# A change to a kernel

A Trainium2 kernel in Tile for eight cores. Each change is traced through the code before it is run; then its result is given, and at the end why.

## The inputs

From the reference program:

~~~python
kernel_name = 'mk_early_fusion_d1_tok_img768_r4_0e612b'
~~~

The reference program's inputs, by name, type and shape, before any split over the cores:

~~~text
x: bfloat16 [32, 3, 224, 224]
txt: bfloat16 [32, 77, 192]
L0_tok_W: bfloat16 [192, 3, 16, 16]
L0_tok_b: bfloat16 [192]
L0_attn_dw_w: bfloat16 [192, 1, 9]
L0_attn_pw_w: bfloat16 [12, 16, 16]
L0_attn_pw_b: bfloat16 [192]
L0_attn_ak_w: bfloat16 [12, 9, 16]
L0_attn_ak_b: bfloat16 [108]
L0_attn_pt_w: bfloat16 [192, 192]
L0_attn_pt_b: bfloat16 [192]
L0_ffn_Wg: bfloat16 [192, 8]
L0_ffn_W1: bfloat16 [8, 192, 1024]
L0_ffn_W2: bfloat16 [8, 512, 192]
~~~

## The kernel

This version passes the check below. Parts that the changes do not touch are left out, as marked.

~~~python
import numpy as np
import ml_dtypes
import concourse.bass as bass
import concourse.tile as tile
from concourse import mybir
from concourse.libnrt import PhysicalAddress
from concourse.replica_groups import get_dma_mask_from_physical
from concourse.libnrt import logical_to_physical_core_id
BF = mybir.dt.bfloat16
F32 = mybir.dt.float32
U32 = mybir.dt.uint32
I32 = mybir.dt.int32
ALU = mybir.AluOpType
ACTF = mybir.ActivationFunctionType
AX = mybir.AxisListType
NB = 4
L = 333
D = 192
T = 111
NT = 3
H = 12
KK = 9
IPG = 16
E = 8
HF = 512
CAP = int(1.2 * 32 * L / E)
REG = 768
CH = 256
RW = 196
BIG = 1 << 20
W = 400
def input_shard_spec():
    c = ("core_a", "core_b", "hbm")
    return {"x": (c, None, None, None), "txt": (c, None, None)}
def _hilbert(p):
    n = 1 << p
    pts = np.zeros((n * n, 2), dtype=np.int32)
    for d in range(n * n):
# ... lines 39 to 51 left out
        pts[d] = (x, y)
    return pts
def _consts():
    c = {}
# ... lines 56 to 85 left out
    c["mk"] = mk
    val = np.zeros((128, 256), np.float32)
    val[0, 0:T] = 1
    val[0, 128:256] = 1
    c["val"] = val
    io = np.tile(np.arange(8, dtype=np.float32), (128, 1))
    z = np.zeros((128, 3 * 384), np.float32)
    z[0:98] = c["pm"]
    a = np.concatenate([si, mk, io], axis=1)
    b2 = np.concatenate([z, ut, val], axis=1)
    return (np.ascontiguousarray(a).astype(ml_dtypes.bfloat16),
            np.ascontiguousarray(b2).astype(ml_dtypes.bfloat16))
BIAS = [0.02 * i for i in range(40)]
class Plan:
    HOP = 0.15
    def __init__(self, slots):
        self.free = {}
        self.slots = {k: [0.0] * n for k, n in slots.items()}
        self.done = {}
        self.live = []
        self.table = "exp"
        self.banks = list(range(slots["mm"]))
        self.cur = None
        self.fill = None
    def take(self):
        k = self.banks.pop(0)
        self.cur["banks"].append(k)
        return k
    def start(self, it):
        op = it["next"]
        if op[0] == "wait":
            if any(k not in self.done for k in op[1]):
                return None
            return max([it["t"]] + [self.done[k] for k in op[1]])
        if op[0] == "acq":
            h = sorted(self.slots[op[1]])
            return None if len(h) < op[2] else max(it["t"], h[op[2] - 1])
        if op[0] == "lat":
            return it["t"]
        return max(it["t"] + self.HOP, self.free.get(op[0], 0.0))
    def step(self, it):
        t = self.start(it)
# ... lines 128 to 130 left out
        elif op[0] == "lat":
            t += op[1]
        elif op[0] != "wait":
            if op[0] == "PE" and self.fill:
                self.fill(t - self.free["PE"])
            t += op[1]
            if len(op) > 2 and op[2] != self.table:
                t += 1.3
                self.table = op[2]
# ... lines 140 to 142 left out
    def pull(self, it):
        self.cur = it
        while True:
            op = it["next"] = next(it["g"], None)
            if op is not None and op[0] == "rel":
                if op[1] == "mm":
                    self.banks += it["banks"]
                    it["banks"] = []
                self.slots[op[1]] += [it["t"]] * op[2]
            elif op is not None and op[0] == "done":
                self.done[op[1]] = it["t"] + (op[2] if len(op) > 2 else 0.0)
            else:
                return
    def add(self, *gens):
        for pr, g in gens:
            it = {"g": g, "t": 0.0, "pr": pr, "banks": []}
            self.pull(it)
            self.live.append(it)
    def run(self, until=lambda: False):
        while not until():
            self.live = [it for it in self.live if it["next"] is not None]
            if not self.live:
                return
            c = [(self.start(it), i) for i, it in enumerate(self.live)]
            i = min((t + self.live[i]["pr"], i) for t, i in c if t is not None)[1]
            self.step(self.live[i])
def kernel(tc: tile.TileContext, ins: dict, outs: list) -> None:
# ... lines 170 to 172 left out
    V, A, G, P, S = nc.vector, nc.scalar, nc.gpsimd, nc.tensor, nc.sync
# ... lines 174 to 186 left out
    er = np.tile(np.arange(8, dtype=np.float32) * REG, (128, 1))
# ... lines 188 to 192 left out
    xd = [nc.dram_tensor(f"xd{q}", [E * REG, RW], BF) for q in range(2)]
    yd = [nc.dram_tensor(f"yd{q}", [2 * L * 2, 192], BF) for q in range(2)]
    import contextlib
    with contextlib.ExitStack() as es:
# ... lines 197 to 200 left out
        fk = es.enter_context(tc.sbuf_pool(name="ffn", bufs=3))
        f6 = es.enter_context(tc.sbuf_pool(name="ffn6", bufs=6))
        f4 = es.enter_context(tc.sbuf_pool(name="ffn4", bufs=4))
# ... lines 204 to 207 left out
        def ct(name, shape, dt=BF):
            return cp.tile(shape, dt, name=name)
        big = ct("big", [128, 8 * NB * NT * 192])
        RV = big[:].rearrange("p (r f) -> p r f", r=8)
        X = [big[:, b * 3136:(b + 1) * 3136].rearrange("p (h w) -> p h w", h=14) for b in range(NB)]
        Wn = big[:, 12544:14080].rearrange("p (c f) -> p c f", c=2)
        Wp = big[:, 14080:15616].rearrange("p (c j o) -> p c j o", c=2, j=8)
        WT = big[0:96, 16128:18176].rearrange("p (j o) -> p j o", j=8)
# ... lines 216 to 219 left out
        ident = si[:, 8:136]
# ... lines 221 to 223 left out
        def load_x(b, sh, eng):
            for c in range(3):
                eng.dma_start(X[b][48 * sh + c * 16:48 * sh + c * 16 + 16, :, 0:224 - 8 * sh],
                              xin[b, c].rearrange("(ph py) w -> py ph w", py=16)[:, :, 8 * sh:224])
        def shift_x(b):
            flat = big[:, b * 3136:(b + 1) * 3136]
            S.dma_start(flat[48:96, 0:3128], flat[0:48, 8:3136])
# ... lines 231 to 263 left out
        akn = ct("akn", [108, 16])
        G.dma_start(akn[:], ins["L0_attn_ak_w"].rearrange("h k i -> (h k) i"))
        ptn = ct("ptn", [128, 2, 192])
        A.dma_start(ptn[:, 0, :], ins["L0_attn_pt_w"][0:128])
        A.dma_start(ptn[0:64, 1, :], ins["L0_attn_pt_w"][128:192])
        with nc.allow_non_contiguous_dma(reason="small"):
            G.dma_start(pwb[:, 0:1], pb[0:128])
# ... lines 271 to 273 left out
        akbr = ct("akbr", [1, 108])
        G.dma_start(akbr[:], ins["L0_attn_ak_b"].rearrange("(o a) -> o a", o=1))
        ptbr = ct("ptbr", [1, 192])
        G.dma_start(ptbr[:], ins["L0_attn_pt_b"].rearrange("(o a) -> o a", o=1))
        tkt = ct("tkt", [128, 2, NT, 2], I32)
        S.dma_start(tkt[:], dr_tk.rearrange("p (a t k) -> p a t k", a=2, t=NT))
# ... lines 280 to 282 left out
        rmask = ct("rmask", [1, 128], F32)
        S.dma_start(rmask[:], dr_mask[bass.ds(pid, 1), :])
        WG = ct("WG", [128, 2, 8])
        G.memset(WG[0:64, 1, :], 0.0)
        S.dma_start(WG[:, 0, :], ins["L0_ffn_Wg"][0:128])
        S.dma_start(WG[64:128, 1, :], ins["L0_ffn_Wg"][128:192])
        HB = [ct(f"HB{b}", [128, NT, 192]) for b in range(NB)]
        XT0 = [ct(f"XT0_{b}", [128, W]) for b in range(NB)]
        XT1 = [ct(f"XT1_{q}", [128, W]) for q in range(NB // 2)]
        XN = [ct(f"XN{b}", [128, 640]) for b in range(NB)]
        H2 = HB
        XK = [ct(f"XK{b}", [128, NT, 2, RW]) for b in range(NB)]
# ... lines 295 to 302 left out
            V.memset(XK[b][:, :, :, 194:196], 0.0)
            G.tensor_copy(XK[b][:, :, :, 192:194].bitcast(I32), tkt[:, b % 2].unsqueeze(3))
        OSB = ct("OSB", [128, NB, NT, 192])
        mh = ct("mh", [128, NT], F32)
        V.memset(mh[:], -0.5)
        TT = NB * NT
        OH = ct("OH", [128, TT, 16])
        WW = ct("WW", [128, TT, 2], F32)
        PS = ct("PS", [128, TT, 16], F32)
        DS = ct("DS", [128, TT, 2], U32)
        MM = [pmm.tile([128, 512], F32, name=f"mm{i}") for i in range(4)]
        turn = [0, 0]
        plan = Plan({"mm": 4, "tp": 2, "ff": 2, "img": 3, "exp": 6, "xg": 4, "act": 4, "xs": 8, "pr": 4})
        for m in MM:
            V.memset(m[:], 0.0)
        def warm(us):
            if us > 0.4 and plan.banks:
                for _ in range(int(0.6 * us / 0.067)):
                    P.matmul(MM[plan.banks[0]][:, 0:128], lhsT=zz[:], rhs=zz[:], start=True, stop=True)
        plan.fill = warm
        def bank():
            return MM[plan.take()][:]
        def bank2():
            return bank().rearrange("p (a f) -> p a f", a=2)
        SL = [ct(f"SL{i}", [128, 2, 256]) for i in range(3)]
        for t_ in SL:
            G.memset(t_[:], 0.0)
        CW = ct("CW", [128, 9, 2, 128])
        AK = ct("AK", [128, 3, 108])
        AKB = ct("AKB", [128, 108])
        PTW = ct("PTW", [128, 3, 192])
        PTB = ct("PTB", [128, 192])
# ... lines 335 to 342 left out
        CA = {}
# ... lines 344 to 347 left out
        ET = mybir.EngineType
        with tc.manual_schedule(engines={ET.PE, ET.DVE}):
            for s in range(2):
                V.tensor_copy(Wp[:, :, :, 48 * s:48 * s + 48],
                              Wn.rearrange("p c (r s j) -> p c s j r", s=2, j=8)[:, :, s])
            for _ in range(44):
                P.matmul(MM[0][:, 0:128], lhsT=zz[:], rhs=zz[:], start=True, stop=True)
            for c in range(2):
                for h in range(2):
                    tp = ptp.tile([128, 1024], BF, name="tp")
                    for i in range(4):
                        P.transpose(tp[0:96, i * 128:(i + 1) * 128], Wp[:, c, 4 * h + i, :], ident)
                    V.tensor_copy(WT[:, 4 * h:4 * h + 4, c * 128:(c + 1) * 128], tp[0:96, 0:512].rearrange("p (j o) -> p j o", j=4))
            V.tensor_copy(tokbf[:], tokb[:])
        W1 = ct("W1", [128, E, 1024])
        W1c = ct("W1c", [128, E, 512])
        W2 = ct("W2", [128, E, 4, 192])
        for e in range(E):
            S.dma_start(W1[:, e, :], ins["L0_ffn_W1"][e, 0:128, :])
            S.dma_start(W1c[0:64, e, :], ins["L0_ffn_W1"][e, 128:192, 512:1024])
            S.dma_start(W1c[64:128, e, :], ins["L0_ffn_W1"][e, 128:192, 0:512])
            S.dma_start(W2[:, e, :, :], ins["L0_ffn_W2"][e].rearrange("(j p) d -> p j d", p=128))
        xz = ct("xz", [128, 3, RW])
        G.memset(xz[:], 0.0)
        G.memset(xz[:, :, 192:194].bitcast(I32), BIG)
        for q in range(2):
            S.dma_start(xd[q][:, :].rearrange("(p i r) w -> p i (r w)", i=16, r=3),
                        xz[:].rearrange("p r w -> p (r w)").unsqueeze(1).to_broadcast([128, 16, 3 * RW]))
        def layernorm(src, out_, nm):
            yield "DVE", 1.23
            st = sk.tile([128, NT, 6], F32, name="st" + nm)
            mv = sk.tile([128, NT, 2], F32, name="mv" + nm)
            for t in range(NT):
# ... lines 381 to 383 left out
            rs = sk.tile([128, NT], F32, name="rs" + nm)
            rv = sk.tile([128, NT], F32, name="rv" + nm)
# ... lines 386 to 389 left out
            nb = sk.tile([128, NT], F32, name="nb" + nm)
            V.scalar_tensor_tensor(nb[:], mv[:, :, 0], -1.0, rs[:], ALU.mult, ALU.mult)
            yield "ACT", 1.3
            for t in range(NT):
                A.activation(out_(t), src[:, t, :], ACTF.Identity, bias=nb[:, t:t + 1], scale=rs[:, t:t + 1])
        def three():
            x0, x1 = bank2(), bank2()
            r = [x0[:, 0, 0:192], x0[:, 1, 0:192], x1[:, 0, 0:192]]
            return tuple(r) + (x0[:, :, 0:192],)
        def evac3(dst, src):
            A.copy(dst[:, 0:2], src[3])
            A.copy(dst[:, 2], src[2])
        def front(b):
            yT = wk.tile([128, 2, 196], BF, name="yT")
            yield "wait", [f"x{b}"]
            yield "acq", "ff", 1
            yield "PE", 1.75
            yps = pff.tile([128, 512], F32, name="ff")
            xv = X[b][0:96].rearrange("p h (w j) -> p j h w", j=16)
# ... lines 409 to 413 left out
            for c in range(2):
                A.activation(yT[:, c, :], yps[:, c * 196:(c + 1) * 196], ACTF.Identity, bias=tokbf[:, c:c + 1])
            yield "rel", "ff", 1
            yield "acq", "tp", 1
            yield "PE", 0.35
            tp = ptp.tile([128, 1024], BF, name="tp")
            tpv = tp[0:98, 0:384].rearrange("p (a d) -> p a d", a=2)
# ... lines 421 to 423 left out
            yb = wk.tile([98, 2, 192], BF, name="yb")
# ... lines 425 to 441 left out
            for src, dst, r0, r1 in ((0, XT0[b], 0, 128), (lo, XT1[b // 2], qq, qq + 64)):
                yield "acq", "tp", 1
                yield "PE", 0.2
                tp = ptp.tile([128, 1024], BF, name="tp")
# ... lines 446 to 452 left out
        def prep():
            yield "wait", ["small"]
            yield "DVE", 0.55
            V.tensor_tensor(bdT[:, 0, :].rearrange("p (h i) -> p h i", i=16),
# ... lines 457 to 463 left out
            tp = ptp.tile([128, 1024], BF, name="tp")
# ... lines 465 to 481 left out
        def prep2():
            yield "wait", ["small2"]
            yield "acq", "tp", 1
            yield "PE", 0.6
            tp = ptp.tile([128, 1024], BF, name="tp")
# ... lines 487 to 506 left out
            tp = ptp.tile([128, 1024], BF, name="tp")
# ... lines 508 to 521 left out
        def conv(q):
            ca = ca_[q] = {}
            yield "wait", [f"front{2 * q}", "prepc"]
            for key, xt in (((0, XT0[2 * q])), ((1, XT0[2 * q + 1])), ((2, XT1[q]))):
                if key == 1:
                    yield "wait", [f"front{2 * q + 1}"]
                yield "acq", "ff", 1
                yield "PE", 1.5
                cps = pff.tile([128, 512], F32, name="ff")
# ... lines 531 to 540 left out
        def attn(b):
            q, p = b // 2, b % 2
            yield "wait", [f"front{2 * q}", f"front{2 * q + 1}", "prep"]
            yield "acq", "img", 1
            yield "acq", "mm", 2
# ... lines 546 to 552 left out
            vs = wk.tile([128, NT, 192], BF, name="vs")
            yield "ACT", 0.6
            evac3(vs, vps)
            yield "rel", "mm", 2
            yield "wait", [f"conv{q}"]
            ca = ca_[q]
            yield "acq", "mm", 1
# ... lines 560 to 567 left out
            mx = sk.tile([128, NT, 12], F32, name="mx")
            yield "DVE", 0.94
            V.tensor_reduce(mx[:], kps[:, 0:324].rearrange("p (t k h) -> p t h k", k=9, h=12), AX.X, ALU.max)
            ks = wk.tile([128, NT, 9, 12], F32, name="ks")
            V.tensor_tensor(ks[:], kview, mx[:].unsqueeze(2).to_broadcast([128, NT, 9, 12]), ALU.subtract)
            ex = wk.tile([128, NT, 9, 12], BF, name="ex")
# ... lines 574 to 577 left out
            sm = sk.tile([128, NT, 12], F32, name="sm")
            V.tensor_reduce(sm[:], ex[:].rearrange("p t k h -> p t h k"), AX.X, ALU.add)
            rc = sk.tile([128, NT, 12], BF, name="rc")
            with nc.allow_low_precision(reason="softmax weights are bf16"):
                V.reciprocal(rc[:], sm[:])
            wt = wk.tile([128, NT, 9, 12], BF, name="wt")
# ... lines 584 to 592 left out
            ws = wk.tile([128, 9, NT, 12], BF, name="ws")
# ... lines 594 to 599 left out
            P.matmul(aps[3], lhsT=ident, rhs=HB[b][:, 0:2, :].rearrange("p t (h d) -> p t d h", d=16), start=True, stop=False)
            P.matmul(aps[2], lhsT=ident, rhs=HB[b][:, 2, :].rearrange("p (h d) -> p d h", d=16), start=True, stop=False)
            last = [max(x for x in range(9) if ((6 - x) % 3 == 2) == w) for w in (False, True)]
            for u in range(NT):
                yield "acq", "pr", 1
                yield "DVE", 0.97
                pr = pk.tile([128, 9, 16, 12], BF, name="pr")
                V.tensor_tensor(pr[:], vs[:, u, :].rearrange("p (d h) -> p d h", h=12).unsqueeze(1).to_broadcast([128, 9, 16, 12]),
                                ws[:, :, u, :].unsqueeze(2).to_broadcast([128, 9, 16, 12]), ALU.mult)
                yield "PE", 0.95
                for k in range(9):
                    t = (u - k + 4) % 3
                    s = (t + k - 4 - u) // 3
                    P.matmul(aps[t], lhsT=si[:, 8 + s:136 + s], rhs=pr[:, k, :, :], start=False, stop=(u == 2 and k == last[t == 2]))
                yield "rel", "pr", 1
            yield "ACT", 0.6
            A.copy(H2[b][:, 0:2].rearrange("p t (h d) -> p t d h", d=16), aps[3].rearrange("p t (d h) -> p t d h", h=12))
            A.copy(H2[b][:, 2].rearrange("p (h d) -> p d h", d=16), aps[2].rearrange("p (d h) -> p d h", h=12))
            yield "rel", "img", 1
            yield "rel", "mm", 2
            yield from layernorm(H2[b], lambda t: XK[b][:, t, 0, 0:192], "2")
            x2 = wk.tile([128, 2, NT, 128], BF, name="x2")
            for c in range(2):
                yield "acq", "tp", 1
                yield "PE", 0.2
                tp = ptp.tile([128, 1024], BF, name="tp")
                for t in range(NT):
                    P.transpose(tp[:, t * 128:t * 128 + 128], XK[b][:, t, 0, c * 64:c * 64 + 128], ident)
                yield "ACT", 0.38
                A.copy(x2[:, c, :, :], tp[:, 0:384].rearrange("p (t n) -> p t n", t=NT))
                yield "rel", "tp", 1
            yield "acq", "mm", 1
            yield "PE", 0.2
            lps = bank()
            for t in range(NT):
# ... lines 635 to 637 left out
            lg = sk.tile([128, NT, 8], F32, name="lg")
            V.tensor_copy(lg[:], lps[:, 0:24].rearrange("p (t e) -> p t e", t=NT))
            m8 = sk.tile([128, NT, 8], F32, name="m8")
            i8 = sk.tile([128, NT, 8], U32, name="i8")
            for t in range(NT):
                V.max(m8[:, t, :], lg[:, t, :])
            for t in range(NT):
                V.max_index(i8[:, t, :], m8[:, t, :], lg[:, t, :])
            ts = slice(b * NT, (b + 1) * NT)
            fi = sk.tile([128, NT, 2], F32, name="fi")
            V.tensor_tensor(WW[:, ts, 0], m8[:, :, 1], m8[:, :, 0], ALU.subtract)
            V.tensor_copy(fi[:], i8[:, :, 0:2])
            oh = OH[:, ts, :].rearrange("p t (k e) -> p t k e", k=2)
            V.tensor_tensor(oh, fi[:].unsqueeze(3).to_broadcast([128, NT, 2, 8]),
                            io8.unsqueeze(1).unsqueeze(1).to_broadcast([128, NT, 2, 8]), ALU.is_equal)
            yield "rel", "mm", 1
            yield "acq", "mm", 1
            yield "PE", 0.25
            pps = bank()
            def rep(tt, n):
                return OH[0:T, tt, :].unsqueeze(1).to_broadcast([T, n, 16])
            mms = [(ut[0:T, 0:128], rep(b * NT + u, NT), 0) for u in range(NT)]
            mms += [(ident[0:T], rep(b * NT + u, NT - 1 - u), u + 1) for u in range(NT - 1)]
            if p:
                mms += [(ut[0:T, 128:256], rep((b - 1) * NT + u, NT), 0) for u in range(NT)]
            for i, (l_, r_, t0) in enumerate(mms):
                P.matmul(pps[:, t0 * 16:48], lhsT=l_, rhs=r_, start=(i == 0), stop=(i == len(mms) - 1))
            yield "DVE", 1.25
            V.tensor_copy(PS[:, ts, :], pps[:, 0:48].rearrange("p (t f) -> p t f", t=NT))
            sp = sk.tile([128, NT, 8], F32, name="sp")
            V.tensor_tensor(sp[:], PS[:, ts, 0:8], PS[:, ts, 8:16], ALU.add)
            V.tensor_tensor(sp[:], sp[:], ert.unsqueeze(1).to_broadcast([128, NT, 8]), ALU.add)
            sq = sk.tile([128, NT, 2, 8], F32, name="sq")
            V.tensor_tensor(sq[:], oh, sp[:].unsqueeze(2).to_broadcast([128, NT, 2, 8]), ALU.mult)
            sd = sk.tile([128, NT, 2], F32, name="sd")
            V.tensor_reduce(sd[:], sq[:], AX.X, ALU.add)
            V.tensor_copy(DS[:, ts, :], sd[:])
            yield "rel", "mm", 1
            yield "done", f"route{b}"
            yield "DVE", 0.25
            V.tensor_copy(XK[b][:, :, 1, 0:192], XK[b][:, :, 0, 0:192])
            for t in range(NT):
                for k in range(2):
                    yield "POOL", 0.95
                    i_ = G.indirect_dma_start(
                        xd[q][:, :], bass.IndirectOffsetOnAxis(ap=DS[0:T, b * NT + t, k:k + 1], axis=0),
                        XK[b][0:T, t, k, :], None)
                    tc.declare_no_dep(i_.ins, group=f"xd{q}", reason="slots are distinct")
                    tc.add_to_no_dep_group(f"xd{q}", i_.ins)
            yield "done", f"disp{b}", 2.0
        XS = {}
        def loads(q):
            yield "wait", [f"disp{2 * q}", f"disp{2 * q + 1}"]
            for e in range(E):
                yield "acq", "xs", 1
                yield "SP", 0.6
                xs = XS[(q, e)] = xk.tile([128, 2, RW], BF, name="xs")
                S.dma_start(xs[:], xd[q][e * REG:e * REG + CH, :].rearrange("(p c) w -> p c w", c=2))
                yield "done", f"load{q}{e}", 2.3
        ET = mybir.EngineType
        def load_counts(engines, ap):
            return nc.values_load_multi_w_load_instructions(
                ap, engines=engines, min_val=0, max_val=2 * L, skip_runtime_bounds_check_because="counts of tokens")[1]
        CN = ct("CN", [128, 2, 8], F32)
        FL = ct("FL", [1, 2, 24], F32)
        FI = ct("FI", [1, 2, 24], F32)
        FM = ct("FM", [1, 2, 8], F32)
        FE = ct("FE", [1, 2, 8], F32)
        FN = ct("FN", [1, 4], F32)
        VT = ct("VT", [1, 2, 2, 8], I32)
        VN = ct("VN", [1, 4], I32)
        CM = ct("CM", [1, 2, 8], I32)
        def counts(q):
            yield "wait", [f"route{2 * q}", f"route{2 * q + 1}"]
            yield "acq", "mm", 1
            yield "PE", 0.4
            cps = bank()
            for k in range(2):
                for t in range(6):
                    P.matmul(cps[:, 0:8], lhsT=ut[0:T, 128:256], rhs=OH[0:T, 6 * q + t, 8 * k:8 * k + 8],
                             start=(k == 0 and t == 0), stop=(k == 1 and t == 5))
            yield "DVE", 0.8
            V.tensor_copy(CN[:, q, :], cps[:, 0:8])
            hf = sk.tile([1, 8], F32, name="hf")
            V.tensor_scalar(hf[:], CN[0:1, q, :], 0.5, 0.25, ALU.mult, ALU.add)
            V.tensor_scalar(hf[:], hf[:], 1.0, 128.0, ALU.max, ALU.min)
            V.tensor_copy(CM[:, q, :], hf[:])
            yield "rel", "mm", 1
            yield "done", f"cnt{q}"
        def shapes(q):
            yield "wait", [f"disp{2 * q + 1}", f"cnt{q}"]
            for eng, ty in ((P, ET.PE), (A, ET.Activation)):
                yield "PE" if eng is P else "ACT", 1.4
                c = 2 if eng is P else 4
                vals = load_counts([ty], CM[0:1, q, 0:8])
                for e in range(0, E, 4):
                    eng.move_shape([eng.shape_register(8 * q + e + i) for i in range(4)],
                                   [[(1, vals[e + i]), (128, c)] for i in range(4)])
            yield "done", f"shape{q}"
        def listing():
            yield "wait", ["cnt0", "cnt1"]
            yield "DVE", 1.3
            V.tensor_tensor(FL[:].rearrange("p q (e m) -> p q e m", m=3), CN[0:1].unsqueeze(3).to_broadcast([1, 2, 8, 3]),
                            ert_[0:1, 8:32].rearrange("p (e m) -> p e m", m=3).unsqueeze(1).to_broadcast([1, 2, 8, 3]), ALU.is_gt)
            V.tensor_tensor(FI[:], FL[:], ert_[0:1, 32:56].unsqueeze(1).to_broadcast([1, 2, 24]), ALU.mult)
            V.tensor_reduce(FN[:, 0:2], FL[:], AX.X, ALU.add)
            for q in range(2):
                V.max(FM[:, q, :], FI[:, q, :])
            V.tensor_tensor(FN[:, 2:3], FN[:, 0:1], FN[:, 1:2], ALU.add)
            V.tensor_scalar(FE[:], FM[:], 1.0 / 3.0, -0.5, ALU.mult, ALU.add)
            V.tensor_copy(VN[:, 0:3], FN[:, 0:3])
            V.tensor_scalar(FE[:], FE[:], 0.0, None, ALU.max)
            V.tensor_copy(VT[:, :, 0, :], FM[:])
            V.tensor_copy(VT[:, :, 1, :], FE[:])
            yield "done", "list"
            yield "wait", ["shape1"]
            yield "PE", 0.1
            yield "done", "branch"
        def expert(q, e):
            yield "wait", [f"load{q}{e}", f"shape{q}"]
            xs = XS[(q, e)]
            SHP, SHA = P.shape_register(8 * q + e), A.shape_register(8 * q + e)
            yield "acq", "exp", 1
            yield "acq", "xg", 1
            yield "acq", "tp", 1
            yield "PE", 0.3
            tx = ptp.tile([128, 2, 512], BF, name="tp")
            for c in range(2):
                P.transpose(tx[:, 0, c * 128:(c + 1) * 128], xs[:, c, 0:128], ident)
                for r in (0, 64):
                    P.transpose(tx[r:r + 64, 1, c * 128:(c + 1) * 128], xs[:, c, 128:192], ident)
            yield "ACT", 0.5
            xg = f4.tile([128, 2, 256], BF, name="xg")
            A.copy(xg[:], tx[:, :, 0:256])
            yield "rel", "tp", 1
            yield "acq", "act", 1
            act = f4.tile([128, 4, 256], BF, name="act")
            for j2 in range(2):
                yield "acq", "ff", 1
                yield "acq", "mm", 1
                yield "PE", 0.6
                gp = pff.tile([128, 2, 256], F32, name="ff")
                hp = bank2()
                pair = ((gp, 512, 0), (hp, 0, 64))
                def cols(ap):
                    return ap.rearrange("p (c n) -> p c n", c=2).shape_from_register(SHP)
                for i in range(2):
                    for dst, off, r in pair:
                        j = (2 * j2 + i) * 128
                        P.matmul(dst[:, i, :], W1c[r:r + 64, e, j:j + 128], xg[r:r + 64, 1, :], start=(i == 0), stop=False)
                for i in range(2):
                    for dst, off, r in pair:
                        j = off + (2 * j2 + i) * 128
                        P.matmul(cols(dst[:, i, :]), W1[:, e, j:j + 128], cols(xg[:, 0, :]), start=False, stop=(i == 1))
                yield "ACT", 0.31, "silu"
                turn[1] += 1
                sl = SL[turn[1] % 3]
                A.activation(sl[:].rearrange("p i (c n) -> p (i c) n", c=2).shape_from_register(SHA),
                             gp[:].rearrange("p i (c n) -> p (i c) n", c=2).shape_from_register(SHA), ACTF.Silu)
                yield "rel", "ff", 1
                yield "DVE", 0.6
                V.tensor_tensor(act[:, 2 * j2:2 * j2 + 2, :], hp, sl[:], ALU.mult)
                yield "rel", "mm", 1
            yield "rel", "xg", 1
            yield "acq", "mm", 1
            yield "PE", 0.78
            yp = bank2()
            for c in range(2):
                for j in range(4):
                    P.matmul(yp[:, c, 0:192], lhsT=act[:, j, c * 128:(c + 1) * 128], rhs=W2[:, e, j, :],
                             start=(j == 0), stop=(j == 3))
            yield "DVE", 0.47
            ys = f6.tile([128, 2, 192], BF, name="ys")
            V.tensor_copy(ys[:], yp[:, :, 0:192])
            yield "rel", "act", 1
            yield "rel", "mm", 1
            for c in range(2):
                yield "POOL", 0.95
                i_ = G.indirect_dma_start(
                    yd[q][:, :], bass.IndirectOffsetOnAxis(ap=xs[:, c, 192:194].bitcast(U32), axis=0),
                    ys[:, c, :], None, oob_is_err=False)
                tc.declare_no_dep(i_.ins, group=f"yd{q}", reason="rows are distinct")
                tc.add_to_no_dep_group(f"yd{q}", i_.ins)
            yield "rel", "exp", 1
            yield "rel", "xs", 1
            yield "done", f"exp{q}{e}", 2.0
        vx = ct("vx", [128, 2, RW])
        vg = ct("vg", [128, 3, 256])
        G.memset(vg[:], 0.0)
        va = ct("va", [128, 4, 256])
        vl = ct("vl", [128, 256])
        vy = ct("vy", [128, 2, 192])
        man = [ET.PE, ET.Activation, ET.DVE, ET.Pool]
        def load_int(ap, hi):
            return nc.values_load(ap, min_val=0, max_val=hi, skip_runtime_bounds_check_because="computed in range")
        def overflow():
            v = load_int(VN[0:1, 2:3], 10)
            B0, B1 = [MM[i] for i in plan.banks[:2]]
            with tc.If(v > 0):
                for q in range(2):
                    n = load_int(VN[0:1, q:q + 1], 5)
                    with tc.For_i(0, n) as i:
                        c_ = load_int(VT[0:1, q, 0, bass.ds(i, 1)], 23)
                        e = load_int(VT[0:1, q, 1, bass.ds(i, 1)], 7)
                        rows = bass.ds(c_ * CH, CH)
                        G.dma_start(vx[:], xd[q][rows, :].rearrange("(p c) w -> p c w", c=2))
                        tx = B0[:].bitcast(BF).rearrange("p (h f) -> p h f", h=2)
                        for c in range(2):
                            P.transpose(tx[:, 0, c * 128:(c + 1) * 128], vx[:, c, 0:128], ident)
                            for r in (0, 64):
                                P.transpose(tx[r:r + 64, 1, c * 128:(c + 1) * 128], vx[:, c, 128:192], ident)
                        A.copy(vg[:, 0, :], tx[:, 0, 0:256])
                        A.copy(vg[0:64, 1, :], tx[0:64, 1, 0:256])
                        A.copy(vg[64:128, 2, :], tx[64:128, 1, 0:256])
                        for j in range(4):
                            for dst, off, r in ((B0, 512, 1), (B1, 0, 2)):
                                P.matmul(dst[:, 0:256], lhsT=W1[:, bass.ds(e, 1), off + j * 128:off + (j + 1) * 128].rearrange("p a f -> p (a f)"),
                                         rhs=vg[:, 0, :], start=True, stop=False)
                                P.matmul(dst[:, 0:256], lhsT=W1c[:, bass.ds(e, 1), j * 128:(j + 1) * 128].rearrange("p a f -> p (a f)"),
                                         rhs=vg[:, r, :], start=False, stop=True)
                            A.activation(vl[:], B0[:, 0:256], ACTF.Silu)
                            V.tensor_tensor(va[:, j, :], B1[:, 0:256], vl[:], ALU.mult)
                        yp = B0[:].rearrange("p (c f) -> p c f", c=2)
                        for c in range(2):
                            for j in range(4):
                                P.matmul(yp[:, c, 0:192], lhsT=va[:, j, c * 128:(c + 1) * 128],
                                         rhs=W2[:, bass.ds(e, 1), j, :].rearrange("p a f -> p (a f)"),
                                         start=(j == 0), stop=(j == 3))
                        V.tensor_copy(vy[:], yp[:, :, 0:192])
                        for c in range(2):
                            G.indirect_dma_start(
                                yd[q][:, :], bass.IndirectOffsetOnAxis(ap=vx[:, c, 192:194].bitcast(U32), axis=0),
                                vy[:, c, :], None, oob_is_err=False)
        WE = ct("WE", [128, TT, 2], F32)
        onef = ct("onef", [1, 128], F32)
        G.memset(onef[:], 1.0)
        def capacity():
            yield "wait", ["cnt0", "cnt1"]
            yield "acq", "mm", 1
            yield "PE", 0.4
            cps_ = bank()
            for t in range(TT):
# ... lines 880 to 886 left out
            V.tensor_tensor(cnt[:], ch[0:1, 0, :], ch[0:1, 1, :], ALU.add)
            yield "rel", "mm", 1
            every = ct("every", [1, 8, 16], F32)
            yield "ACT", 0.25, "silu"
            th = ct("th", [128, TT], F32)
            A.activation(th[:], WW[:, :, 0], ACTF.Tanh, scale=0.5)
            yield "DVE", 0.15
            V.tensor_scalar(WE[:, :, 1], th[:], 0.5, 0.5, ALU.mult, ALU.add)
            V.tensor_scalar(WE[:, :, 0], th[:], -0.5, 0.5, ALU.mult, ALU.add)
            yield "wait", ["disp3"]
            yield "POOL", 1.0
            cc = ccs[0] = es.enter_context(tc.collective(replica_groups=[list(range(8))], shared_outs=[every[:], RV], sems=4))
# ... lines 899 to 902 left out
            em = ct("em", [1, 8, 16], F32)
            V.tensor_tensor(em[:], every[:], rmask[:].rearrange("p (r f) -> p r f", r=8), ALU.mult)
            bs = ct("bs", [1, 16], F32)
            V.tensor_reduce(bs[:], em[:].rearrange("p r f -> p f r"), AX.X, ALU.add)
            yield "acq", "mm", 1
            yield "PE", 0.1
            bps = bank()
            P.matmul(bps[:, 0:16], lhsT=onef[:], rhs=bs[:], start=True, stop=True)
            yield "DVE", 1.75
            base = ct("base", [128, 2, 16], F32)
# ... lines 913 to 915 left out
            V.tensor_tensor(pos[:].rearrange("p (a t) f -> p a t f", a=2), PS[:].rearrange("p (a t) f -> p a t f", a=2),
                            base[:].unsqueeze(2).to_broadcast([128, 2, 6, 16]), ALU.add)
            V.tensor_tensor(pos[:], pos[:], OH[:], ALU.mult)
            kp = ct("kp", [128, TT, 2], F32)
            V.tensor_reduce(kp[:], pos[:].rearrange("p t (k e) -> p t k e", k=2), AX.X, ALU.add)
# ... lines 921 to 925 left out
        def combine(b):
            q, p = b // 2, b % 2
            yield "wait", ["over"] + [f"exp{q}{e}" for e in range(E)]
            yield "SP", 0.4
            yy = pk.tile([128, 9, 16, 12], BF, name="pr")[:].rearrange("p a b c -> p (a b c)")[:, 0:1152].rearrange("p (t k d) -> p t k d", t=NT, k=2)
            S.dma_start(yy[0:T].rearrange("p t k d -> p (t k d)"),
                        yd[q][p * 2 * L:(p + 1) * 2 * L, :].rearrange("(p r) d -> p (r d)", p=T))
            yield "lat", 2.2
            yield "wait", ["cap"]
            ac = wk.tile([128, NT, 192], BF, name="ac")
            yield "ACT", 1.04
            for t in range(NT):
                A.activation(yy[0:T, t, 1, :], yy[0:T, t, 1, :], ACTF.Copy, scale=WE[0:T, b * NT + t, 1:2])
            yield "DVE", 1.1
            for t in range(NT):
                V.scalar_tensor_tensor(ac[0:T, t, :], yy[0:T, t, 0, :], WE[0:T, b * NT + t, 0:1], H2[b][0:T, t, :], ALU.mult, ALU.add)
            yield "DVE", 0.4
            V.tensor_tensor(OSB[0:T, b], ac[0:T], yy[0:T, :, 1, :], ALU.add)
            yield "done", f"comb{b}"
        ov = out.rearrange("(r b) (p t) d -> b p r (t d)", b=NB, t=NT)
        def arms(engines):
            for arm in tc.SwitchCoreId(engines, n=256):
                me = arm.logical % 8
                l0 = arm.logical - me
                yield arm, me, [logical_to_physical_core_id(l0 + r, arm.node_id_4) for r in range(8)]
        def send(arm, me, phys, sem, b0, b1):
            pa = PhysicalAddress.from_phys(phys[0], node_id=arm.node_id_4)
            ccs[0].remote_dma(RV[0:T, me, b0 * 576:b1 * 576], OSB[0:T, b0:b1].rearrange("p b t d -> p (b t d)"),
                          remote_sem=ccs[0].sems[sem], pid=pa.pnc, routing_id=pa.rid,
                          dma_engine_mask=get_dma_mask_from_physical(phys[me], phys[0]))
        def store(phys, sem, b0, b1):
            tot = 0
            for r in range(1, 8):
                tot += bin(get_dma_mask_from_physical(phys[r], phys[0])).count("1")
            for b in range(b0, b1):
                S.dma_start(ov[b, :, 0], OSB[0:T, b].rearrange("p t d -> p (t d)"))
            ccs[0].wait_inc(ccs[0].sems[sem], tot, acquire=[RV[:, :, b0 * 576:b1 * 576]])
            for b in range(b0, b1):
                S.dma_start(ov[b, :, 1:8], RV[0:T, 1:8, b * 576:(b + 1) * 576])
        Pool, SP = mybir.EngineType.Pool, mybir.EngineType.SP
        def stream(*gens):
            for g in gens:
                yield from g
        ET = mybir.EngineType
        plan.done.update(x0=18.0, x1=22.3, x2=26.5, x3=27.5, small=18.0, small2=22.0)
        plan.free.update(PE=17.9, ACT=20.0, DVE=18.5, POOL=25.0)
        with tc.manual_schedule(engines=set(man)):
            gens = [front(0), front(1), prep(), prep2(), conv(0), attn(0), attn(1), front(2), front(3), conv(1),
                    attn(2), attn(3), counts(0), shapes(0), loads(0), *[expert(0, e) for e in range(E)],
                    counts(1), shapes(1), listing(), capacity(), loads(1), *[expert(1, e) for e in range(E)],
                    combine(0), combine(1), combine(2), combine(3)]
            plan.add(*zip(BIAS, gens))
            plan.run(lambda: "branch" in plan.done and len(plan.banks) >= 2)
        overflow()
        plan.done["over"] = 0.0
        with tc.manual_schedule(engines=set(man)):
            plan.run(lambda: "comb1" in plan.done)
        for arm, me, phys in arms([Pool, SP]):
            if me:
                send(arm, me, phys, 0, 0, 2)
            else:
                ccs[0].wait_entry_barrier(synchronizes=[RV])
                store(phys, 0, 0, 2)
        with tc.manual_schedule(engines=set(man)):
            plan.run()
        for arm, me, phys in arms([Pool, SP]):
            if me:
                send(arm, me, phys, 1, 2, 3)
                send(arm, me, phys, 2, 3, 4)
# ... lines 995 to 998 left out
~~~

## The check

Each version is built for the chip and then run in the instruction-level simulator with its race detector on. The run must end, and the outputs must be finite and agree with the reference within bounds. A version can fail by a data race, a semaphore race, a deadlock, NaN or inf, wrong values, a read of memory that it has not written, or a refusal by the build. The simulator fills memory that was never written with NaN and refuses most reads of bytes that still belong to an earlier tile. Tile gives a tile its slot at its first write; tiles of one tag take their slots in the order in which the code first writes them, while other ready work may be reordered; a deadlock over slots is found when the kernel is built. The race detector takes semaphore waits and drains, with what follows from them, as order. Queue order serves between TensorE's matmuls and transposes, except in the row-tile case below; on another engine it does not order a compute instruction's write after an earlier compute instruction's read, whatever the distance. It also counts as data races, when nothing orders them, two engines on one PSUM bank and 32-partition quadrant, reads included; two matmuls from different row tiles of one tiling mode into one bank and quadrant; and two Pool instructions in which different Q7 cores both read or both write the same 16 partitions, the cores being counted from each operand's start partition. A wait on an engine's compute instruction covers its earlier compute instructions. Most reads of SBUF or PSUM bytes last written under another tensor's name are refused, padding included.

## Change 1, to the kernel above

~~~diff
--- before.py
+++ after.py
@@ -95,7 +95,12 @@
     b2 = np.concatenate([z, ut, val], axis=1)
     return (np.ascontiguousarray(a).astype(ml_dtypes.bfloat16),
             np.ascontiguousarray(b2).astype(ml_dtypes.bfloat16))
-BIAS = [0.02 * i for i in range(40)]
+BIAS = [
+        0.749, 0.438, 0.741, 0.469, 0.408, 0.661, 0.523, 0.831, 0.628, 0.974, 0.708,
+        0.663, 1.255, 1.47, 1.502, 0.748, 0.905, 0.653, 0.65, 0.341, 0.641, 0.726,
+        0.651, 0.638, 0.784, 2.557, 0.832, 1.295, 0.537, 0.841, 0.734, 1.086, 0.784,
+        0.653, 0.774, 0.716, 0.758, 0.0, 0.671, 2.567,
+        ]
 class Plan:
     HOP = 0.15
     def __init__(self, slots):
@@ -312,7 +317,7 @@
         DS = ct("DS", [128, TT, 2], U32)
         MM = [pmm.tile([128, 512], F32, name=f"mm{i}") for i in range(4)]
         turn = [0, 0]
-        plan = Plan({"mm": 4, "tp": 2, "ff": 2, "img": 3, "exp": 6, "xg": 4, "act": 4, "xs": 8, "pr": 4})
+        plan = Plan({"mm": 4, "tp": 2, "ff": 2, "img": 3, "exp": 6, "xg": 4, "act": 3, "xs": 8, "pr": 4})
         for m in MM:
             V.memset(m[:], 0.0)
         def warm(us):
@@ -359,13 +364,12 @@
                         P.transpose(tp[0:96, i * 128:(i + 1) * 128], Wp[:, c, 4 * h + i, :], ident)
                     V.tensor_copy(WT[:, 4 * h:4 * h + 4, c * 128:(c + 1) * 128], tp[0:96, 0:512].rearrange("p (j o) -> p j o", j=4))
             V.tensor_copy(tokbf[:], tokb[:])
-        W1 = ct("W1", [128, E, 1024])
-        W1c = ct("W1c", [128, E, 512])
+        W1 = ct("W1", [128, E, 2, 1024])
+        G.memset(W1[0:64, :, 1, :], 0.0)
         W2 = ct("W2", [128, E, 4, 192])
         for e in range(E):
-            S.dma_start(W1[:, e, :], ins["L0_ffn_W1"][e, 0:128, :])
-            S.dma_start(W1c[0:64, e, :], ins["L0_ffn_W1"][e, 128:192, 512:1024])
-            S.dma_start(W1c[64:128, e, :], ins["L0_ffn_W1"][e, 128:192, 0:512])
+            S.dma_start(W1[:, e, 0, :], ins["L0_ffn_W1"][e, 0:128, :])
+            S.dma_start(W1[64:128, e, 1, :], ins["L0_ffn_W1"][e, 128:192, :])
             S.dma_start(W2[:, e, :, :], ins["L0_ffn_W2"][e].rearrange("(j p) d -> p j d", p=128))
         xz = ct("xz", [128, 3, RW])
         G.memset(xz[:], 0.0)
@@ -763,32 +767,28 @@
             yield "PE", 0.3
             tx = ptp.tile([128, 2, 512], BF, name="tp")
             for c in range(2):
-                P.transpose(tx[:, 0, c * 128:(c + 1) * 128], xs[:, c, 0:128], ident)
-                for r in (0, 64):
-                    P.transpose(tx[r:r + 64, 1, c * 128:(c + 1) * 128], xs[:, c, 128:192], ident)
+                for h in range(2):
+                    P.transpose(tx[:, h, c * 128:(c + 1) * 128], xs[:, c, h * 64:h * 64 + 128], ident)
             yield "ACT", 0.5
             xg = f4.tile([128, 2, 256], BF, name="xg")
             A.copy(xg[:], tx[:, :, 0:256])
             yield "rel", "tp", 1
             yield "acq", "act", 1
-            act = f4.tile([128, 4, 256], BF, name="act")
+            act = fk.tile([128, 4, 256], BF, name="act")
             for j2 in range(2):
                 yield "acq", "ff", 1
                 yield "acq", "mm", 1
-                yield "PE", 0.6
+                yield "PE", 0.7
                 gp = pff.tile([128, 2, 256], F32, name="ff")
                 hp = bank2()
-                pair = ((gp, 512, 0), (hp, 0, 64))
-                def cols(ap):
-                    return ap.rearrange("p (c n) -> p c n", c=2).shape_from_register(SHP)
-                for i in range(2):
-                    for dst, off, r in pair:
-                        j = (2 * j2 + i) * 128
-                        P.matmul(dst[:, i, :], W1c[r:r + 64, e, j:j + 128], xg[r:r + 64, 1, :], start=(i == 0), stop=False)
-                for i in range(2):
-                    for dst, off, r in pair:
-                        j = off + (2 * j2 + i) * 128
-                        P.matmul(cols(dst[:, i, :]), W1[:, e, j:j + 128], cols(xg[:, 0, :]), start=False, stop=(i == 1))
+                for dst, off in ((gp, 512), (hp, 0)):
+                    for i in range(2):
+                        j = 2 * j2 + i
+                        for c in range(2):
+                            P.matmul(dst[:, i, :].rearrange("p (c n) -> p c n", c=2).shape_from_register(SHP),
+                                     W1[:, e, c, off + j * 128:off + (j + 1) * 128],
+                                     xg[:, c, :].rearrange("p (c n) -> p c n", c=2).shape_from_register(SHP),
+                                     start=(c == 0), stop=(c == 1))
                 yield "ACT", 0.31, "silu"
                 turn[1] += 1
                 sl = SL[turn[1] % 3]
@@ -822,11 +822,11 @@
             yield "rel", "xs", 1
             yield "done", f"exp{q}{e}", 2.0
         vx = ct("vx", [128, 2, RW])
-        vg = ct("vg", [128, 3, 256])
-        G.memset(vg[:], 0.0)
-        va = ct("va", [128, 4, 256])
-        vl = ct("vl", [128, 256])
-        vy = ct("vy", [128, 2, 192])
+        spare = CW[:].rearrange("p a b c -> p (a b c)")
+        vg = spare[:, 0:512].rearrange("p (a f) -> p a f", a=2)
+        va = spare[:, 512:1536].rearrange("p (a f) -> p a f", a=4)
+        vl = spare[:, 1536:1792]
+        vy = spare[:, 1792:2176].rearrange("p (a f) -> p a f", a=2)
         man = [ET.PE, ET.Activation, ET.DVE, ET.Pool]
         def load_int(ap, hi):
             return nc.values_load(ap, min_val=0, max_val=hi, skip_runtime_bounds_check_because="computed in range")
@@ -843,27 +843,23 @@
                         G.dma_start(vx[:], xd[q][rows, :].rearrange("(p c) w -> p c w", c=2))
                         tx = B0[:].bitcast(BF).rearrange("p (h f) -> p h f", h=2)
                         for c in range(2):
-                            P.transpose(tx[:, 0, c * 128:(c + 1) * 128], vx[:, c, 0:128], ident)
-                            for r in (0, 64):
-                                P.transpose(tx[r:r + 64, 1, c * 128:(c + 1) * 128], vx[:, c, 128:192], ident)
-                        A.copy(vg[:, 0, :], tx[:, 0, 0:256])
-                        A.copy(vg[0:64, 1, :], tx[0:64, 1, 0:256])
-                        A.copy(vg[64:128, 2, :], tx[64:128, 1, 0:256])
+                            for h in range(2):
+                                P.transpose(tx[:, h, c * 128:(c + 1) * 128], vx[:, c, h * 64:h * 64 + 128], ident)
+                        A.copy(vg, tx[:, :, 0:256])
                         for j in range(4):
-                            for dst, off, r in ((B0, 512, 1), (B1, 0, 2)):
-                                P.matmul(dst[:, 0:256], lhsT=W1[:, bass.ds(e, 1), off + j * 128:off + (j + 1) * 128].rearrange("p a f -> p (a f)"),
-                                         rhs=vg[:, 0, :], start=True, stop=False)
-                                P.matmul(dst[:, 0:256], lhsT=W1c[:, bass.ds(e, 1), j * 128:(j + 1) * 128].rearrange("p a f -> p (a f)"),
-                                         rhs=vg[:, r, :], start=False, stop=True)
-                            A.activation(vl[:], B0[:, 0:256], ACTF.Silu)
-                            V.tensor_tensor(va[:, j, :], B1[:, 0:256], vl[:], ALU.mult)
+                            for dst, off in ((B0, 512), (B1, 0)):
+                                for c in range(2):
+                                    P.matmul(dst[:, 0:256], lhsT=W1[:, bass.ds(e, 1), c, off + j * 128:off + (j + 1) * 128].rearrange("p a f -> p (a f)"),
+                                             rhs=vg[:, c, :], start=(c == 0), stop=(c == 1))
+                            A.activation(vl, B0[:, 0:256], ACTF.Silu)
+                            V.tensor_tensor(va[:, j, :], B1[:, 0:256], vl, ALU.mult)
                         yp = B0[:].rearrange("p (c f) -> p c f", c=2)
                         for c in range(2):
                             for j in range(4):
                                 P.matmul(yp[:, c, 0:192], lhsT=va[:, j, c * 128:(c + 1) * 128],
                                          rhs=W2[:, bass.ds(e, 1), j, :].rearrange("p a f -> p (a f)"),
                                          start=(j == 0), stop=(j == 3))
-                        V.tensor_copy(vy[:], yp[:, :, 0:192])
+                        V.tensor_copy(vy, yp[:, :, 0:192])
                         for c in range(2):
                             G.indirect_dma_start(
                                 yd[q][:, :], bass.IndirectOffsetOnAxis(ap=vx[:, c, 192:194].bitcast(U32), axis=0),
~~~

### Trace

1. The hunks, in order.
   - `BIAS`: `0.02 * i` becomes a list of literals. It sets the priority `pr` of each generator in `plan.add(*zip(BIAS, gens))`, so it alters emission order.
   - `Plan`: `"act"` goes from 4 to 3.
   - Weights: `W1` becomes `[128, E, 2, 1024]`, with a Pool memset on partitions 0-63 of half 1. `W1c` goes.
   - `expert`: one 128-column transpose per `(c, h)`; `act` moves from `f4` to `fk` (3 buffers); every matmul into `gp` and `hp` is now register-shaped; the PE cost is 0.7.
   - Scratch: `vg`, `va`, `vl`, `vy` become views of `CW`.
   - `overflow`: it uses the new layout.

2. `BIAS` length. Rows of 11, 11, 11 and 7 make 40. The generators are 10 up to `conv(1)`, 15 up to `loads(0)`, 23 with the first experts, 28 up to `loads(1)`, 36 with the second experts, and 40 with the four combines. `zip` drops none. The last row holds indices 33 to 39: 0.653, 0.774, 0.716, 0.758, 0.0, 0.671, 2.567. So `combine(0)` (36) has 0.758, `combine(1)` (37) has 0.0, `combine(2)` has 0.671 and `combine(3)` has 2.567. Before, `combine(0)` had 0.72 and `combine(1)` 0.74.

3. Does any emission point rely on the order of generators? The first run stops on `"branch" in plan.done and len(plan.banks) >= 2`; `branch` is set by `listing` after `list` and `shape1`, which are named waits. The second stops on `plan.run(lambda: "comb1" in plan.done)`, and the next code is `send(arm, me, phys, 0, 0, 2)` or `store(phys, 0, 0, 2)`. Both read `OSB[0:T, 0]` and `OSB[0:T, 1]`. Only `comb1` is tested; `comb0` is assumed.

4. The second run by hand. Both generators begin with `yield "wait", ["over"] + [...]` for the same q = 0. `over` is set only before this run, so neither has moved. Let X be the time at which all waited keys are done, and suppose `cap` and the engines are free.
   - Wait: keys X for `combine(1)` and X+0.758 for `combine(0)`. The former steps.
   - `combine(1)` SP: start X+0.15, end X+0.55. `lat` ends at X+2.75.
   - `combine(0)` wait at key X+0.758; SP start X+0.55, end X+0.95; `lat` ends at X+3.15.
   - `combine(1)`: `cap` at X+2.75, ACT from X+2.90 to X+3.94, next DVE start X+4.09.
   - `combine(0)`: `cap` at key X+3.908; ACT start X+3.94, key X+4.698.
   - `combine(1)`: first DVE X+4.09 to X+5.19; second DVE start X+5.34.
   - `combine(0)`: ACT to X+4.98; first DVE start X+5.19, key X+5.948.
   - `combine(1)`: second DVE at key X+5.34 steps, writes `OSB[0:T, 1]`, and `pull` records `comb1`.
   The `until()` test is now true and `run` returns. `combine(0)` still stands before its first DVE block.

5. Could a late `cap` or busy engines reverse this? Both walk the same list of operations. At any operation which both face, `combine(1)` has a time no later than `combine(0)`, the same `free` entry, and a smaller `pr`, so its key is smaller and it steps first. That carries from one operation to the next, up to the last DVE block. With `cap` at a late C: `combine(1)` finishes with key C+2.59, while `combine(0)` waits at its first DVE with key C+3.198. Other generators change `free` for both alike. Part of `step` is left out; the printed choice `min((t + self.live[i]["pr"], i) ...)` is what decides.

6. What the reads then meet. The only printed write of batch 0 is `V.tensor_tensor(OSB[0:T, b], ac[0:T], yy[0:T, :, 1, :], ALU.add)` inside `combine(0)`, and it is emitted by the third `plan.run()`, after the first `arms` block. `OSB` is a private `ct` tile with no memset in the printed lines. Tile derives dependencies from the order in which accesses are traced, so the later write is made to follow the earlier read; no wait makes the read follow it. On cores with `me` nonzero the remote DMA takes `OSB[0:T, 0:2]` with batch 0 unwritten; on core 0, `S.dma_start(ov[b, :, 0], OSB[0:T, b]...)` does so for b = 0. No later store repeats batch 0 in the printed lines; the end of the kernel is left out. That is a read of never-written bytes, filled with NaN, and a failure.

7. The other places. Slots: `act` is acquired from 3 and `fk` has `bufs=3`; `rel act` comes after the `yp` matmuls that last read it. Plan and pool agree, and a holder of `act` waits only for `ff` and `mm`, which each round releases.

8. Space. `W1` is 8*2*1024*2 = 32768 B per partition against 16384 + 8192 before: +8192. `act` falls from 4*2048 to 3*2048: -2048. `vg`, `va`, `vl`, `vy` give back 1536 + 2048 + 512 + 768 = 4864. Net growth is 1280 B; the total cannot be formed with lines left out.

9. Contraction. `xs[:, c, 64:192]` puts features 128-191 on rows 64-127 of `tx[:, 1]`, facing `W1[64:128, e, 1, :]`. Rows 0-63 repeat features 64-127 against zeros from `G.memset(W1[0:64, :, 1, :], 0.0)`. The memset and the DMAs write disjoint partitions, and `xg` copies only written columns. The arithmetic holds.

10. Accumulation in one bank: for each `i`, c = 0 has start and c = 1 follows at once. The Trainium skill's PSUM page says that `first_mm` clears bits over the whole bank, not data, so the start for i = 1 leaves the finished i = 0 sums alone. Correct.

11. `hp` is read over all 256 columns while the matmuls now write only the first `CM` of each 128. Are the rest readable? They belong to the same `MM` tile, set by `V.memset(m[:], 0.0)` and later only by its own uses. Stale columns become stale token rows of `yp`, whose index is `BIG` and whose scatter is dropped with `oob_is_err=False`. `gp` is read through `SHA`, with the same counts as `SHP`, so no unwritten column of it is read.

12. `CW` as scratch: 9*2*128 = 2304 columns, of which 2176 are used. `branch` follows `cnt1`, which needs the routes of `attn(2)` and `attn(3)`, which wait on `conv1`; the conv matmuls are emitted earlier. `vg`, `va`, `vl` and `vy` are each written in full before being read, under the name `CW`. Sound.

13. Weighing: the new expert layout traces clean. The fault is the priority list together with the stop on `comb1` alone: with 0.0 against 0.758, batch 0 of `OSB` is sent and stored before its producer is emitted, on every schedule the printed planner can give. The forecast is a failure by a read of never-written SBUF, which might instead be reported as NaN in the output.

Verdict before the run: it reads memory that it has not written, or goes out of bounds (chance of passing: 6 in 100).

### Result

The version read memory that it had not written, or went out of bounds.

~~~text
concourse.bass_interp.WorkerFailure: Worker process crashed during simulation: 1 (exit code 1), 2 (exit code 1), 3 (exit code 1), 4 (exit code 1), 5 (exit code 1), 6 (exit code 1), 7 (exit code 1), 8 (exit code 1)
Worker 1 raised RuntimeError: Attempt to read data for sbuf tensor OH_241 (id: 46) accessed memory that's uninitialized
(The other workers' errors are in this exception's `raised`, and on stderr.)
~~~

## Trying a fix

The message names `OH`. `attn(b)` writes its three tiles; odd b also reads its predecessor's through `rep((b - 1) * NT + u, NT)`, without waiting for it. Both attentions of a pair await the same keys. The new `BIAS` gives `attn(0)` 0.661 and `attn(1)` 0.523, so `attn(1)` leads and reads `OH` tiles 0-2 before their write is emitted; `attn(3)` at 0.663 leads `attn(2)` at 0.708 likewise. The repair must order emission: `route{b-1}` follows that write, and between `rel` and `acq` no bank is held. The same slip stands twice more: the `comb1` stop (steps 3 to 6), and `shapes`, where `disp3` alone lets `branch`, hence `overflow`, precede `attn(2)`'s scatters. Both get the missing key; the new priorities stay.

~~~diff
--- before.py
+++ after.py
@@ -656,4 +656,6 @@
                             io8.unsqueeze(1).unsqueeze(1).to_broadcast([128, NT, 2, 8]), ALU.is_equal)
             yield "rel", "mm", 1
+            if p:
+                yield "wait", [f"route{b - 1}"]
             yield "acq", "mm", 1
             yield "PE", 0.25
@@ -730,5 +732,5 @@
             yield "done", f"cnt{q}"
         def shapes(q):
-            yield "wait", [f"disp{2 * q + 1}", f"cnt{q}"]
+            yield "wait", [f"disp{2 * q}", f"disp{2 * q + 1}", f"cnt{q}"]
             for eng, ty in ((P, ET.PE), (A, ET.Activation)):
                 yield "PE" if eng is P else "ACT", 1.4
@@ -976,5 +978,5 @@
         plan.done["over"] = 0.0
         with tc.manual_schedule(engines=set(man)):
-            plan.run(lambda: "comb1" in plan.done)
+            plan.run(lambda: "comb0" in plan.done and "comb1" in plan.done)
         for arm, me, phys in arms([Pool, SP]):
             if me:
~~~

Every `OH` tile is now written before its reader is emitted, and both batches of `OSB` before the first send. The even attention never waits on the odd one, and the odd one waits with no planner slot held, so no cycle arises. No space is added. The remaining risk is an order assumption in left-out lines of `front`, `prep` or `conv`, or a pool slot deadlock under the shifted emission. A pass is likely. Chance of passing: 83 in 100.

The patched version passed the check.

The pass confirms that `OH` needed the order; it was not run on a chip. The patch cures that fault and keeps the change. The message does not say which pair failed, and parts of `attn` and `step` are left out, so the lead of the odd attention rests on the printed keys and priorities. The `comb0` and `disp` hunks were not tested alone. That `disp3` "lets `branch`" come before `attn(2)`'s scatters was not shown, and that `shapes` wait predates the change. `route{b - 1}` also waits for `PS` and `DS`, more than `OH` needs, so some freedom to overlap a pair is given up.

## Why change 1 failed

Tile derives dependencies from the order in which accesses are traced, so a read emitted before the write gets no wait for it; the later write is made to follow the read. Before the change `BIAS` rose by 0.02 per generator, which favoured `attn(0)` and `attn(2)` over their partners; no named wait did. The same rule covers `OSB`: a stop condition has to ensure that every batch that is sent has been emitted.

On a chip. The result would be wrong too: the instruction order itself reads `OH` before its value exists, giving wrong slot numbers. This was not run.

The trace in hindsight. The outcome was reached by another cause: steps 4 to 6 settled on `OSB`, while the run stopped on `OH`. The `OSB` fault follows from the printed planner, and the patched version guards against it, but no run shows it.

Step 3 is where the real cause was missed. It asked about generator order, tested only the two stop conditions, and never compared the entries of the two attentions of a pair, nor asked what one reads of the other's. It also calls `list` a named wait; in the printed code `list` is only a `done` mark, and `listing` waits for `cnt0`, `cnt1` and `shape1`.

Step 13 is false in "The fault is the priority list together with the stop on `comb1` alone": a second unguarded dependence exists, and it is the one reported.

Step 5 leaned on the left-out part of `step`, as it said. Step 8's sum holds: 8192 - 2048 - 4864 = 1280.

Step 9 is false in "The memset and the DMAs write disjoint partitions": the DMA into `W1[:, e, 0, :]` also writes partitions 0-63. It fills half 0 and the memset fills half 1, so their bytes are still disjoint and the step's conclusion stands.

To carry over. When a change alters the priorities of a planner that fixes emission order, list every read in one generator of a buffer that another generator writes, and check that something other than the old priorities, such as a named wait, puts the write first.
